# A change to a kernel

A Trainium2 kernel in raw Bass for eight cores. Each change is traced through the code before it is run; then its result is given, and at the end why.

## The inputs

From the reference program:

~~~python
kernel_name = 'mk_recurrent_d1_jaxref_2048_9c1908'
def setup_inputs(seed: int = 0):
    np.random.seed(seed)
    _w = jnp.asarray
    def _L0_attn_setup():
        import jax, jax.numpy as jnp
        import numpy as np
        B, T, FEATS, HEAD = (2, 2048, 2048, 16)
        DIM_HEAD = FEATS // HEAD
        EPS = float(jnp.finfo(jnp.float32).eps)
        def _rms_norm(u, g):
            return u * jax.lax.rsqrt(jnp.mean(u * u, axis=-1, keepdims=True) + EPS) * g
        key = jax.random.key(seed)
        kx, kw = jax.random.split(key)
        x = jax.random.normal(kx, (B, T, FEATS), dtype=jnp.float32)
        W = jax.random.normal(kw, (FEATS, FEATS), dtype=jnp.float32) / np.sqrt(FEATS)
        g1 = jnp.ones((DIM_HEAD,), dtype=jnp.float32)
        g2 = jnp.ones((DIM_HEAD,), dtype=jnp.float32)
        g3 = jnp.ones((DIM_HEAD,), dtype=jnp.float32)
        return {'x': x, 'W': W, 'g1': g1, 'g2': g2, 'g3': g3}
    _L0_attn_in = _L0_attn_setup()
    def _L0_ffn_setup():
        import jax, jax.numpy as jnp
        import numpy as np
        HIDDEN = 2048
        INTER = 8192
        B, S = (4, 1024)
        def _qmatmul(x, w_int8, scale):
            y = jnp.einsum('bsh,ho->bso', x, w_int8.astype(x.dtype))
            return y * scale
        key = jax.random.key(seed)
        ks = jax.random.split(key, 7)
        x = jax.random.normal(ks[0], (B, S, HIDDEN), dtype=jnp.float32)
        w_gate = jax.random.randint(ks[1], (HIDDEN, INTER), -128, 128, dtype=jnp.int32).astype(jnp.int8)
        w_up = jax.random.randint(ks[2], (HIDDEN, INTER), -128, 128, dtype=jnp.int32).astype(jnp.int8)
        w_down = jax.random.randint(ks[3], (INTER, HIDDEN), -128, 128, dtype=jnp.int32).astype(jnp.int8)
        s_gate = jax.random.uniform(ks[4], (INTER,), dtype=jnp.float32) * 0.02 + 0.001
        s_up = jax.random.uniform(ks[5], (INTER,), dtype=jnp.float32) * 0.02 + 0.001
        s_down = jax.random.uniform(ks[6], (HIDDEN,), dtype=jnp.float32) * 0.02 + 0.001
        return {'x': x, 'w_gate': w_gate, 'w_up': w_up, 'w_down': w_down, 's_gate': s_gate, 's_up': s_up, 's_down': s_down}
    _L0_ffn_in = _L0_ffn_setup()
    _d = {
        "L0_attn_x": _L0_attn_in["x"],
        "L0_attn_W": _L0_attn_in["W"],
        "L0_attn_g1": _L0_attn_in["g1"],
        "L0_attn_g2": _L0_attn_in["g2"],
        "L0_attn_g3": _L0_attn_in["g3"],
        "L0_ffn_w_gate": _L0_ffn_in["w_gate"],
        "L0_ffn_w_up": _L0_ffn_in["w_up"],
        "L0_ffn_w_down": _L0_ffn_in["w_down"],
        "L0_ffn_s_gate": _L0_ffn_in["s_gate"],
        "L0_ffn_s_up": _L0_ffn_in["s_up"],
        "L0_ffn_s_down": _L0_ffn_in["s_down"],
    }
    _x0 = _d["L0_attn_x"]
    _d["L0_attn_x"] = jax.random.normal(jax.random.fold_in(jax.random.key(seed), 1), (4, 2048, 2048), dtype=_x0.dtype)
    del _x0
    return _d
~~~

## The kernel

This version passes the check below. Parts that the changes do not touch are left out, as marked.

~~~python
import numpy as np
import ml_dtypes
import concourse.bass as bass
import concourse.mybir as mybir
from concourse.bass_utils import run_bass_kernel_spmd
from contextlib import ExitStack
F32 = mybir.dt.float32
BF16 = mybir.dt.bfloat16
I8 = mybir.dt.int8
AF = mybir.ActivationFunctionType
AX = mybir.AxisListType
ALU = mybir.AluOpType
KB = 1024
NTB = 16
NH = 16
NT = 2048
NC = 2048
ITOT = 8192
SEMAPHORES = (
    "ident_in", "small_in", "consts_set", "gq_set",
    "x_in0", "x_in1", "x_in2", "x_in3", "x_hi0", "x_hi1", "x_hi2", "x_hi3", "xT_in0", "xT_in1",
    "first_in0", "first_in1", "first_in2", "first_gate", "first_up", "first_tanh", "first_gated", "first_fused",
# ... lines 23 to 32 left out
def build():
    nc = bass.Bass("TRN2", target_bir_lowering=False)
    x_in = nc.dram_tensor("x_in", [NT, NC], F32, kind="ExternalInput")
    wt_in = nc.dram_tensor("wt_in", [NC, NC], F32, kind="ExternalInput")
    ws_in = nc.dram_tensor("ws_in", [NC, NC], F32, kind="ExternalInput")
    gs_in = nc.dram_tensor("gs_in", [128, 132], F32, kind="ExternalInput")
    gr_in = nc.dram_tensor("gr_in", [1, 256], F32, kind="ExternalInput")
    wgu_in = nc.dram_tensor("wgu_in", [64, 128, 2, 16, 128], I8, kind="ExternalInput")
    wd_in = nc.dram_tensor("wd_in", [64, 128, 4, 512], I8, kind="ExternalInput")
    sd_in = nc.dram_tensor("sd_in", [1, NC], F32, kind="ExternalInput")
    id_in = nc.dram_tensor("id_in", [128, 128], BF16, kind="ExternalInput")
    out_hbm = nc.dram_tensor("out", [1024, NC], F32, kind="ExternalOutput")
    s_dram = nc.dram_tensor("s_dram", [1024, NC], BF16, kind="Internal")
    base = (nc.sbuf_base + 31) & ~31
    def sb(name, shape, dtype, off):
        return nc.alloc_sbuf_tensor_at(name, shape, dtype, offset=base + off)
# ... lines 49 to 51 left out
    E = sb("E", [128, 24, 1024], BF16, 96 * KB)
    fuse_a = sb("fuse_a", [128, 4, 1024], BF16, 192 * KB)
    fuse_b = sb("fuse_b", [128, 2, 1024], BF16, 202 * KB + 864)
    XS = sb("XS", [128, 2560], BF16, 202 * KB + 864)
# ... lines 56 to 105 left out
    with ExitStack() as ctx:
        PS = ctx.enter_context(nc.psum_tensor("PS", [128, 4096], F32))
        sem = {n: ctx.enter_context(nc.semaphore(n)) for n in SEMAPHORES}
# ... lines 109 to 111 left out
        wt_ld = [ctx.enter_context(nc.semaphore(f"wt_in{i}")) for i in range(8)]
        ws_ld = [ctx.enter_context(nc.semaphore(f"ws_in{i}")) for i in range(16)]
        wgu_ld = [ctx.enter_context(nc.semaphore(f"wgu_in{i}")) for i in range(4)]
        wd_ld = [ctx.enter_context(nc.semaphore(f"wd_in{i}")) for i in range(8)]
        xr_ld = [ctx.enter_context(nc.semaphore(f"xr_in{i}")) for i in range(4)]
        sb_ld = [ctx.enter_context(nc.semaphore(f"sb_in{i}")) for i in range(4)]
        o_st = [ctx.enter_context(nc.semaphore(f"out_st{i}")) for i in range(4)]
# ... lines 119 to 121 left out
        UNITS = ([(tb, q) for q in range(4) for tb in range(4)]
                 + [(tb, q) for tb in range(4, 14) for q in range(4)]
                 + [(14, 0), (14, 1), (15, 0), (15, 1), (14, 2), (14, 3), (15, 2), (15, 3)])
        def unit_bank(i):
            return 512 * ((i + 2) % 6)
        def x_place(tb):
            return tb if tb < 4 else tb % 2
        def x_landed(tb):
            return 16 if tb < 4 else 16 * ((tb - 4) // 2 + 2)
        def last_unit(tb):
            return max(i for i, (tile, q) in enumerate(UNITS) if tile == tb)
        def turn_bank(tb, grp):
            return (2 + 4 * (tb == 1) + grp) % 8
        SLOTS = 24
        def row_block(row):
            return (row + 8) % 16
        def slot_of(s):
            if s < 16:
                return 8 + s // 2, 8 * (s % 2)
            return s - 16, 0
        def column_blocks(s):
            rb, first = slot_of(s)
            if not first:
                return (0, 4)
            return (12, 8) if rb < 12 else (12,)
        def e_slot(h, row):
            return (16 * h + row) % 24
        def first_bank(b, up):
            return 512 * ((6, 0, 4)[b] + up)
        EARLY = 19
        Y_SLOT = (8, 9, 10, 11, 12, 13, 14, 15, 16, 17, 19, 20, 22, 23)
        FILL = (1, 1, 3, 1, 3, 3, 3, 3, 2, 2, 2, 2, 1, 1, 1, 1, 1, 1, 0, 0, 0, 0, 0, 0)
        FILL_0 = (8,) * 2 + (3, 3, 2) * 4 + (2,) * 4 + (1,) * 4 + (2,) * 2
        SUMS = {17: (8, 9, 10, 11), 18: (0, 1), 19: (2,), 20: (3, 4), 21: (5,), 22: (6, 7)}
        def unit_in(h):
            return h + 1
        def U(e):
            return (1, 3, 5)[e] if e < 3 else e + 3
        LATE = EARLY + 3
        def wgu_place(blk):
            return 2 + blk % 2 if blk < 11 else blk % 4
        def wgu_loads(blk):
            return sum(wgu_place(b) == wgu_place(blk) for b in range(blk + 1))
        def fuse_at(blk):
            if blk < 4:
                return fuse_a[:, blk, :]
            if blk < 6:
                return fuse_c[:, blk - 4, :]
            if blk == 10:
                return fuse_e[:, :]
            if blk == 63:
                return fuse_b[:, 0, :]
            return fuse_d[:, {6: 5, 7: 7, 8: 1, 9: 3, 11: 0, 12: 2, 13: 4, 14: 6}.get(blk, blk - 7), :]
        def early_bank(e):
            return 512 * {0: 6, 17: 0}.get(e, 4)
        def late_bank(u):
            return 1024 * ((u - LATE) % 4)
        def down_bank(rt):
            return 512 * ((rt + 4) % 8)
        WS_ORDER = tuple(range(2, 15)) + (1, 15, 0)
        def ws_half(fc, half):
            if fc == 1:
                return fuse_b[:, half, :]
            if 2 <= fc < 7 or fc == 15:
                return rn[:, 2 * min(fc, 7) + half, 1024:2048]
            return ws[fc - 7 if fc else 8][:, 1024 * half:1024 * (half + 1)]
        @block.tensor
        def pe(t):
            t.wait_ge(sem["ident_in"], 16)
            def turn_xn(tb, grp):
                if tb % 2 and grp < 2:
                    t.wait_ge(sem["xn_half"], tb // 2 + 1)
                else:
                    t.wait_ge(sem["xn_set"], tb + 1)
                if tb >= 2:
                    t.wait_ge(sem["xnT_set"], grp + (1 if tb == 2 else 7))
                ofs = 512 * turn_bank(tb, grp)
                for kk in range(4):
# ... lines 200 to 204 left out
                mm.then_inc(sem["xn_turned"], 1)
            def first_matmuls(b, up, half):
                ofs = first_bank(b, up) + 256 * half
                for k in range(16):
                    if b == 0 and up == 0 and k % 4 == 0:
                        grp = k // 4
                        if half == 0 and grp < 2:
                            t.wait_ge(sem["xnT_set"], 5 + grp)
                        elif half == 0:
                            t.wait_ge(sem["xnT_copied"], grp - 1)
                        elif grp < 2:
                            t.wait_ge(sem["xnT_copied"], 3 + grp)
                        else:
                            t.wait_ge(sem["xnT_set"], 9 + grp)
                    mm = t.matmul(PS[:, ofs:ofs + 256], wgu_first[b][:, up, k, :],
                                  xnT_lo[:, k, 256 * half:256 * (half + 1)],
                                  start=(k == 0), stop=(k == 15))
                if half:
                    mm.then_inc(sem["first_up" if up else "first_gate"], 1)
            for tb in range(2):
                for grp in range(4):
# ... lines 226 to 237 left out
            for up in range(2):
                for k in range(16):
                    mm = t.matmul(PS[:, first_bank(2, up):first_bank(2, up) + 512],
                                  wgu_first[2][:, up, k, :], xnT_lo[:, k, 0:512],
                                  start=(k == 0), stop=(k == 15))
                mm.then_inc(sem["first_up" if up else "first_gate"], 1)
            def unit(i, a, b):
                tb, q = UNITS[i]
                if a == 0:
                    if tb >= 4:
                        t.wait_ge(xT_ld[tb % 2], 16 * ((tb - 4) // 2 + 1))
                    if i in (2, 3):
                        t.wait_ge(sem["first_fused"], 3)
                    elif i in (4, 5):
                        t.wait_ge(sem["first_fused"], 2)
                    if i >= 6:
                        t.wait_ge(sem["rn_set"], i - 5)
                pofs = unit_bank(i)
                for k in range(a, b):
                    if tb == 0 and k % 8 == 0:
                        t.wait_ge(wt_ld[2 * q + k // 8], 16)
                    lhsT = (xnT_lo[:, k, 128 * tb:128 * (tb + 1)] if tb < 8
                            else xnT_t[tb % 2][:, k, :])
                    mm = t.matmul(PS[:, pofs:pofs + 512], lhsT,
                                  whT[:, k, 512 * q:512 * (q + 1)],
                                  start=(k == 0), stop=(k == 15))
# ... lines 264 to 272 left out
            def y_matmul(h, m):
                row, n = divmod(m, 2)
                if n == 0:
                    t.wait_ge(sem["z_set"], 16 * h + row + 1)
                if m == 0:
                    t.wait_ge(sem["fbc_set"], h + 1)
                mm = t.matmul(PS[:, 3072 + 512 * n:3584 + 512 * n],
                              rn[:, h, 128 * row_block(row):128 * (row_block(row) + 1)],
                              E[:, e_slot(h, row), 512 * n:512 * (n + 1)],
                              start=(row == 0), stop=(row == 15))
                if m == 31:
                    mm.then_inc(sem["y_done"], 1)
            def early_matmul(e, m):
                blk, half = divmod(U(e), 2)
                up, k = divmod(m, 16)
                pofs = early_bank(e) + 512 * up
                if m == 0:
                    t.wait_ge(wgu_ld[wgu_place(blk)], 16 * wgu_loads(blk))
                    if e == 0:
                        t.wait_ge(sem["first_fused"], 2)
                    elif e == 1:
                        t.wait_ge(sem["rn_set"], 64)
                    elif e <= 16:
                        t.wait_ge(sem["cs_kept"], e - 1)
                        t.wait_ge(sem["cs_copied"], e - 1)
                    elif e == 18:
                        t.wait_ge(sem["cs_kept"], NH)
                        t.wait_ge(sem["cs_copied"], NH)
                elif m == 16:
                    if 2 <= e <= 16:
                        t.wait_ge(sem["frow_set"], e - 1)
                    elif e == 18:
                        t.wait_ge(sem["frow_set"], NH)
                mm = t.matmul(PS[:, pofs:pofs + 512], wgu[wgu_place(blk)][:, up, k, :],
                              xnT_lo[:, k, 512 * half:512 * (half + 1)],
                              start=(k == 0), stop=(k == 15))
                if m == 15:
                    mm.then_inc(sem["early_gate"], 1)
                elif m == 31:
                    mm.then_inc(sem["early_up"], 1)
            def y_row(h, row):
                for n in range(2):
                    y_matmul(h, 2 * row + n)
            def turn_f(h):
                t.wait_ge(sem["f_set"], h + 1)
                t.wait_ge(sem["early_fused"], h + 2)
                t.matmul(PS[0:16, 2560:2688], f_hl[:, :], ident[:, :],
                         start=True, stop=True).then_inc(sem["f_turned"], 1)
            def spread_f(h):
                t.wait_ge(sem["frow_set"], h + 1)
                if h >= 1:
                    t.wait_ge(sem["y_set"], h)
                else:
                    t.wait_ge(sem["sel_set"], 1)
                for jb in range(8):
                    mm = t.matmul(PS[:, 3072 + 128 * jb:3072 + 128 * (jb + 1)], sel[:, jb, :],
                                  frow[:, :], start=True, stop=True)
                mm.then_inc(sem["f_spread"], 1)
            t.wait_ge(sem["consts_set"], 3)
            for h in range(NH):
                t.wait_ge(sem["rnTq_set"], h + 1)
                fill = 0
                for s in range(SLOTS):
                    if h == 0 and s < 2:
                        t.wait_ge(sem["rn_set"], 60 + 2 * s)
                    if SLOTS * h + s >= 2:
# ... lines 339 to 346 left out
                    if h >= 1:
                        if h >= 2 and s < 2:
                            y_row(h - 2, 14 + s)
                        if s == 2:
                            turn_f(h - 1)
                        elif s == 3:
                            spread_f(h - 1)
                        for m in range(fill, fill + FILL[s]):
                            early_matmul(unit_in(h), m)
                        fill += FILL[s]
                        if s in Y_SLOT:
                            y_row(h - 1, Y_SLOT.index(s))
                    else:
                        for m in range(fill, fill + FILL_0[s]):
                            early_matmul(m // 32, m % 32)
                        fill += FILL_0[s]
                    if s == 17:
                        t.wait_ge(sem["early_gated"], unit_in(h) + 1 if h >= 1 else 2)
                    for jb in SUMS.get(s, ()):
                        if jb < 8:
                            parts = [E[:, e_slot(h, row), 128 * jb:128 * (jb + 1)]
                                     for row in range(8)]
                        else:
                            parts = [XS[:, 512 * row + 128 * (jb - 8):512 * row + 128 * (jb - 7)]
                                     for row in range(4)]
                        for i, part in enumerate(parts):
                            mm = t.matmul(PS[:, 2048 + jb:2049 + jb], part, ones_c[:, :],
                                          start=(i == 0), stop=(i == len(parts) - 1))
                        if jb == 7:
                            mm.then_inc(sem["cs_done"], 1)
            y_row(NH - 2, 14)
            y_row(NH - 2, 15)
            t.wait_ge(sem["exp_done"], SLOTS * NH - 1)
            for m in range(32):
                if m == 4:
                    turn_f(NH - 1)
                elif m == 12:
                    spread_f(NH - 1)
                early_matmul(17, m)
            for row in range(2):
                y_row(NH - 1, row)
            t.wait_ge(sem["exp_done"], SLOTS * NH)
            for m in range(32):
                early_matmul(18, m)
                if m % 8 == 7:
                    y_row(NH - 1, 2 + m // 8)
            t.wait_ge(sem["early_fused"], EARLY - 1)
            for tb, part in ([(0, WS_ORDER[:14]), (1, WS_ORDER[:14]), (0, WS_ORDER[14:]),
                              (1, WS_ORDER[14:])] + [(tb, WS_ORDER) for tb in range(2, 8)]):
                pofs = (tb % 2) * 2048
                if tb == 1:
                    t.wait_ge(sem["early_fused"], EARLY)
                    t.wait_ge(sem["y_set"], NH)
                elif tb >= 2:
                    t.wait_ge(sem["s_staged"], tb - 1)
                for fc in part:
                    if tb == 0:
                        if 2 <= fc <= 11:
# ... lines 405 to 407 left out
                    for n in range(4):
                        mm = t.matmul(
                            PS[:, pofs + 512 * n:pofs + 512 * (n + 1)],
                            lhsT, ws_half(fc, n // 2)[:, 512 * (n % 2):512 * (n % 2 + 1)],
                            start=(fc == WS_ORDER[0]), stop=(fc == 0))
                    if fc == 0:
                        mm.then_inc(sem["s_done"], 1)
            for u in range(LATE, 128):
                blk, half = divmod(u, 2)
                pg = late_bank(u)
                w = wgu[wgu_place(blk)]
                if half == 0:
                    t.wait_ge(wgu_ld[wgu_place(blk)], 16 * wgu_loads(blk))
                if u == LATE:
                    t.wait_ge(sem["s_staged"], 7)
                elif u == LATE + 2:
                    t.wait_ge(sem["s_staged"], 8)
                elif u >= LATE + 4:
                    t.wait_ge(sem["fuse_set"], u - LATE - 3)
                for k in range(16):
                    t.matmul(PS[:, pg:pg + 512], w[:, 0, k, :],
                             xnT_lo[:, k, 512 * half:512 * (half + 1)],
                             start=(k == 0), stop=(k == 15))
                for k in range(16):
                    mm = t.matmul(PS[:, pg + 512:pg + 1024], w[:, 1, k, :],
                                  xnT_lo[:, k, 512 * half:512 * (half + 1)],
                                  start=(k == 0), stop=(k == 15))
                mm.then_inc(sem["gu_done"], 1)
            for oc in range(4):
                for q in range(12):
                    grp = 16 * oc + q
                    t.wait_ge(wd_ld[grp % 8], 16 * (grp // 8 + 1))
                    for rt in range(8):
                        if grp == 0:
                            t.wait_ge(sem["fuse_set"], 125 - LATE + rt // 2)
                        elif q == 0:
                            t.wait_ge(sem["dn_scaled"], 8 * (oc - 1) + rt + 1)
                        for u in range(4):
                            mm = t.matmul(PS[:, down_bank(rt):down_bank(rt) + 512],
                                          fuse_at(4 * q + u)[:, 128 * rt:128 * (rt + 1)],
                                          wdb[grp % 8][:, u, :],
                                          start=(q == 0 and u == 0), stop=False)
                        if rt == 7:
                            mm.then_inc(sem["dn_group"], 1)
                for rt in range(8):
                    for q in range(12, 16):
                        grp = 16 * oc + q
                        if rt == 0:
                            t.wait_ge(wd_ld[grp % 8], 16 * (grp // 8 + 1))
                            if grp == 15:
                                t.wait_ge(sem["fuse_set"], 128 - LATE)
                        for u in range(4):
                            mm = t.matmul(PS[:, down_bank(rt):down_bank(rt) + 512],
                                          fuse_at(4 * q + u)[:, 128 * rt:128 * (rt + 1)],
                                          wdb[grp % 8][:, u, :],
                                          start=False, stop=(q == 15 and u == 3))
                        if q == 15:
                            mm.then_inc(sem["dn_done"], 1)
                        elif rt == 7:
                            mm.then_inc(sem["dn_group"], 1)
        @block.vector
        def dve(v):
            def gains():
# ... lines 471 to 489 left out
            def stats(tb):
                for c in range(4):
                    if c == 0:
                        v.wait_ge(x_ld[x_place(tb)], x_landed(tb))
                    elif tb < 4 and c == 2:
                        v.wait_ge(x_hi[tb], 16)
                    v.bn_stats(ln_part[tb % 2][:, c, :],
# ... lines 497 to 504 left out
            def copy_xnT(tb, grp):
                ofs = 512 * turn_bank(tb, grp)
                v.wait_ge(sem["xn_turned"], 4 * tb + grp + 1)
                v.tensor_copy(xnT_lo[:, 4 * grp:4 * (grp + 1), 128 * tb:128 * (tb + 1)],
                              PS[:, ofs:ofs + 512]).then_inc(sem["xnT_set"], 1)
            def first_gate(b):
                ofs = first_bank(b, 0)
                v.wait_ge(sem["first_tanh"], b + 1)
                if b:
                    v.wait_ge(sem["first_fused"], b)
                v.scalar_tensor_tensor(
                    w_sq[1][:, :], w_sq[0][:, :], 1.0, PS[:, ofs:ofs + 512],
                    ALU.add, ALU.mult).then_inc(sem["first_gated"], 1)
            def first_product(b):
                ofs = first_bank(b, 1)
                v.wait_ge(sem["first_gated"], b + 1)
                v.wait_ge(sem["first_up"], b + 1)
                v.scalar_tensor_tensor(
                    fuse_at(b)[:, 0:512], PS[:, ofs:ofs + 512],
                    hgu[:, b:b + 1], w_sq[1][:, :],
                    ALU.mult, ALU.mult).then_inc(sem["first_fused"], 1)
            def sums(i):
                v.wait_ge(sem["w_sq"], i + 1)
                v.reduce_sum(rmsS[i % 2][:, :],
                             bass.AP(w_sq[i % 2], 0, [[512, 128], [128, 4], [1, 128]]),
                             axis=AX.X).then_inc(sem["w_red"], 1)
            def norm(i):
                tb, q = UNITS[i]
                v.wait_ge(sem["w_rs"], 2 * i + 2)
                v.tensor_tensor(
                    bass.AP(rn, 4 * q * 2048 + tb * 128, [[32768, 128], [2048, 4], [1, 128]]),
                    bass.AP(PS, unit_bank(i), [[4096, 128], [128, 4], [1, 128]]),
                    bass.AP(rsv[i % 2], 0, [[8, 128], [1, 4], [0, 128]]),
                    ALU.mult).then_inc(sem["rn_set"], 1)
# ... lines 539 to 554 left out
            def turned_and_scaled(h):
                v.wait_ge(rnT_ld[h % 2], 16 * (h // 2 + 1))
                v.tensor_scalar_mul(rnTq[h % 2][:, :, :], rnT[h % 2][:, :, :],
                                    gv[:, 2:3]).then_inc(sem["rnTq_set"], 1)
            def row_sums(h):
                v.wait_ge(sem["exp_done"], SLOTS * (h + 1))
                v.wait_ge(sem["cs_kept"], h + 1)
                v.wait_ge(sem["cs_copied"], h + 1)
                v.tensor_add(Sc[:, :], S1[h % 2][:, :], S2[h % 2][:, :]).then_inc(sem["s_all"], 1)
                v.wait_ge(sem["s_all"], h + 1)
                v.reciprocal(rS[h % 2][:, :], Sc[:, :]).then_inc(sem["rs_set"], 1)
                v.wait_ge(sem["rs_set"], h + 1)
                if h >= 1:
                    v.wait_ge(sem["f_turned"], h)
                v.tensor_copy(f_hl[:, 0:8], rS[h % 2][:, 0:8]).then_inc(sem["f_high"], 1)
                v.wait_ge(sem["f_high"], h + 1)
                v.tensor_sub(f_hl[:, 8:16], rS[h % 2][:, 0:8],
                             f_hl[:, 0:8]).then_inc(sem["f_set"], 1)
            def rows_of_f(h):
                v.wait_ge(sem["f_turned"], h + 1)
                if h >= 1:
                    v.wait_ge(sem["f_spread"], h)
                v.tensor_copy(frow[:, :], PS[0:16, 2560:2688]).then_inc(sem["frow_set"], 1)
            def keep_f(h):
                v.wait_ge(sem["f_spread"], h + 1)
                if h >= 1:
                    v.wait_ge(sem["z_set"], 16 * h)
                v.tensor_copy(f_bc[:, :], PS[:, 3072:4096]).then_inc(sem["fbc_set"], 1)
            def scale_row(h, row):
                if row == 0:
                    v.wait_ge(sem["fbc_set"], h + 1)
                rb = row_block(row)
                v.scalar_tensor_tensor(
                    E[:, e_slot(h, row), :], f_bc[:, :], rS[h % 2][:, rb:rb + 1],
                    E[:, e_slot(h, row), :], ALU.add, ALU.mult).then_inc(sem["z_set"], 1)
            def result(h):
                v.wait_ge(sem["y_done"], h + 1)
                v.tensor_scalar_mul(rn[:, h, 0:1024], PS[:, 3072:4096],
                                    gv[:, 3:4]).then_inc(sem["y_set"], 1)
            def early_gate(e):
                pofs = early_bank(e)
                v.wait_ge(sem["early_tanh"], e + 1)
                if e >= 1:
                    v.wait_ge(sem["early_fused"], e)
                v.scalar_tensor_tensor(
                    early_g[:, :], early_e[:, :], 1.0, PS[:, pofs:pofs + 512],
                    ALU.add, ALU.mult).then_inc(sem["early_gated"], 1)
            def early_product(e):
                blk, half = divmod(U(e), 2)
                pofs = early_bank(e) + 512
                v.wait_ge(sem["early_gated"], e + 1)
                v.wait_ge(sem["early_up"], e + 1)
                v.scalar_tensor_tensor(
                    fuse_at(blk)[:, 512 * half:512 * (half + 1)], PS[:, pofs:pofs + 512],
                    hgu[:, blk:blk + 1], early_g[:, :],
                    ALU.mult, ALU.mult).then_inc(sem["early_fused"], 1)
            for i in range(64):
                sums(i)
                if i >= 1:
                    norm(i - 1)
                if i % 4 == 3 and 7 <= i < 55:
                    stats((i - 7) // 4 + 4)
                if i == 62:
# ... lines 618 to 622 left out
            for h in range(NH):
                if h >= 1:
# ... lines 625 to 629 left out
                    for row in range(5):
                        scale_row(h - 1, row)
                    early_gate(unit_in(h))
                    for row in range(5, 10):
                        scale_row(h - 1, row)
                else:
                    early_gate(0)
                    early_product(0)
                if h + 1 < NH:
                    if h >= 1:
                        v.wait_ge(sem["att_done"], SLOTS * h)
                    turned_and_scaled(h + 1)
                if h >= 1:
                    for row in range(10, 12):
                        scale_row(h - 1, row)
                    early_product(unit_in(h))
                    for row in range(12, 15):
                        scale_row(h - 1, row)
                else:
                    early_gate(1)
                    early_product(1)
                v.wait_ge(sem["cs_done"], h + 1)
                v.tensor_copy(S2[h % 2][:, 0:8], PS[:, 2048:2056]).then_inc(sem["cs_kept"], 1)
                v.tensor_tensor(S2[h % 2][:, 12:16], PS[:, 2056:2060], S2[h % 2][:, 12:16],
                                ALU.add).then_inc(sem["cs_copied"], 1)
                if h >= 1:
                    scale_row(h - 1, 15)
            row_sums(NH - 1)
            result(NH - 2)
            rows_of_f(NH - 1)
            keep_f(NH - 1)
            for row in range(2):
                scale_row(NH - 1, row)
            for e in (17, 18):
                early_gate(e)
                early_product(e)
                for row in range(6 * (e - 17) + 2, 6 * (e - 16) + 2):
                    scale_row(NH - 1, row)
            for row in range(14, 16):
                scale_row(NH - 1, row)
            result(NH - 1)
            for tb in range(8):
                v.wait_ge(sem["s_done"], tb + 1)
                if tb >= 2:
                    v.wait_ge(s_st[tb % 2], 16 * (tb // 2))
                v.tensor_copy(s_stage[tb % 2][:, :],
                              PS[:, (tb % 2) * 2048:(tb % 2) * 2048 + 2048]).then_inc(sem["s_staged"], 1)
            for u in range(LATE, 128):
                blk, half = divmod(u, 2)
                pu = late_bank(u) + 512
                v.wait_ge(sem["gu_done"], u - LATE + 1)
                v.wait_ge(sem["silu_set"], u - LATE + 1)
                if u == 78:
                    v.wait_ge(s_st[0], 64)
                    v.wait_ge(s_st[1], 64)
                v.scalar_tensor_tensor(
                    fuse_at(blk)[:, 512 * half:512 * (half + 1)], PS[:, pu:pu + 512],
                    suv[:, blk:blk + 1], silu_t[u % 2][:, :],
                    ALU.mult, ALU.mult).then_inc(sem["fuse_set"], 1)
            v.wait_ge(sem["sd_in"], 16)
            def span(i):
                return (0, 512) if i < 31 else (256 * (i - 31), 256 * (i - 30))
            def scale_bank(i):
                oc, rt = divmod(min(i, 31), 8)
                a, b = span(i)
                v.wait_ge(sem["dn_done"], min(i, 31) + 1)
                if i >= 2:
                    v.wait_ge(sem["dn_out"], i - 1)
                v.tensor_tensor(dsc[i % 2][:, a:b], PS[:, down_bank(rt) + a:down_bank(rt) + b],
                                sd_bc[:, 512 * oc + a:512 * oc + b],
                                ALU.mult).then_inc(sem["dn_scaled"], 1)
# ... lines 701 to 714 left out
            for i in range(33):
                if i == 31:
                    scale_bank(32)
                elif i < 30 and i % 8 != 7:
                    scale_bank(i + 1)
                gate_and_add(i)
                if i == 30 or i < 30 and i % 8 == 7:
                    scale_bank(i + 1)
        @block.scalar
        def act(s):
# ... lines 725 to 756 left out
            def root(i):
                s.wait_ge(sem["w_red"], i + 1)
                if i >= 2:
                    s.wait_ge(sem["rn_set"], i - 1)
                s.activation(rsv[i % 2][:, 0:4], rmsS[i % 2][:, :], AF.Ln, bias=eps[:, 1:2],
                             scale=1.0).then_inc(sem["w_rs"], 1)
                s.wait_ge(sem["w_rs"], 2 * i + 1)
                s.activation(rsv[i % 2][:, 0:4], rsv[i % 2][:, 0:4], AF.Exp, bias=0.0,
                             scale=-0.5).then_inc(sem["w_rs"], 1)
            def copy_xnT(tb, grp):
                ofs = 512 * turn_bank(tb, grp)
                s.wait_ge(sem["xn_turned"], 4 * tb + grp + 1)
                s.copy(xnT_lo[:, 4 * grp:4 * (grp + 1), 128 * tb:128 * (tb + 1)],
                       PS[:, ofs:ofs + 512]).then_inc(sem["xnT_copied"], 1)
# ... lines 771 to 786 left out
            for i in range(64):
                pofs = unit_bank(i)
                s.wait_ge(sem["w_done"], i + 1)
                if i >= 2:
                    s.wait_ge(sem["w_red"], i - 1)
                else:
                    s.wait_ge(sem["first_fused"], 3)
                s.activation(w_sq[i % 2][:, :], PS[:, pofs:pofs + 512], AF.Square,
                             bias=0.0, scale=128.0 ** -0.5).then_inc(sem["w_sq"], 1)
                if i >= 1:
                    root(i - 1)
                if i % 4 == 1 and 9 <= i < 57:
                    normalize((i - 9) // 4 + 4)
            s.wait_ge(sem["shift_set"], 2)
            def early_tanh(e):
                blk, pofs = U(e) // 2, early_bank(e)
                s.wait_ge(sem["early_gate"], e + 1)
                if e >= 1:
                    s.wait_ge(sem["early_gated"], e)
                s.activation(early_e[:, :], PS[:, pofs:pofs + 512], AF.Tanh, bias=0.0,
                             scale=hsg[:, blk:blk + 1]).then_inc(sem["early_tanh"], 1)
            for h in range(NH):
                for sl in range(SLOTS):
                    rb, first = slot_of(sl)
                    scores = PS[:, 1024 * (sl % 2):1024 * (sl % 2 + 1)]
                    s.wait_ge(sem["att_done"], SLOTS * h + sl + 1)
                    if first:
                        total = S2[h % 2][:, rb:rb + 1]
                        if h >= 1 and sl == 1:
                            s.wait_ge(sem["cs_done"], h)
                        if rb < 12:
                            dst = XS[:, 512 * (rb - 8):512 * (rb - 8) + 1024]
                        else:
                            scores = PS[:, 1024 * (sl % 2):1024 * (sl % 2) + 512]
                            dst = scores
                    else:
                        dst, total = E[:, e_slot(h, (rb + 8) % 16), :], S1[h % 2][:, rb:rb + 1]
                    s.activation(dst, scores, AF.Exp, bias=shift[:, 1:2], scale=1.0,
                                 accum_out=total).then_inc(sem["exp_done"], 1)
                    if h == 0 and sl == 0:
                        root(63)
                    if h == 0 and sl in (3, 14):
                        early_tanh(sl // 8)
                    elif h >= 1 and sl == 7:
                        early_tanh(unit_in(h))
            for e in range(17, EARLY):
                early_tanh(e)
            for u in range(LATE, 128):
                blk, i = u // 2, u - LATE
                pg = late_bank(u)
                s.wait_ge(sem["gu_done"], i + 1)
                if i >= 2:
                    s.wait_ge(sem["fuse_set"], i - 1)
                s.activation(silu_t[u % 2][:, :], PS[:, pg:pg + 512], AF.Silu,
                             bias=0.0, scale=sgv[:, blk:blk + 1]).then_inc(sem["silu_set"], 1)
            for i in range(33):
                a, b = (0, 512) if i < 31 else (256 * (i - 31), 256 * (i - 30))
                s.wait_ge(sem["dn_scaled"], i + 1)
                if i >= 2:
# ... lines 846 to 849 left out
        def sp_queue(y):
            def load_x(tb):
                y.dma_start(out=x_t[x_place(tb)][:, :],
                            in_=x_in[128 * tb:128 * (tb + 1), :]).then_inc(x_ld[x_place(tb)], 16)
# ... lines 854 to 860 left out
            for tb in range(4, NTB):
# ... lines 862 to 864 left out
                y.dma_start_transpose(
                    out=(xnT_lo[:, :, 128 * tb:128 * (tb + 1)] if tb < 8
                         else xnT_t[tb % 2][:, :, :]),
                    in_=xn_t[tb % 2][:, :]).then_inc(xT_ld[tb % 2], 16)
                if tb + 2 < NTB:
                    load_x(tb + 2)
            y.wait_ge(sem["rn_set"], 59)
            def turn(h):
                y.dma_start_transpose(
                    out=rnT[h % 2][:, :, :], in_=rn[:, h, :]).then_inc(rnT_ld[h % 2], 16)
# ... lines 875 to 884 left out
            y.wait_ge(s_st[1], 64)
            y.wait_ge(sem["gu_done"], 128 - LATE)
            y.dma_start(out=sd_bc[:, :],
                        in_=bass.AP(sd_in, 0, [[0, 128], [1, 2048]])).then_inc(sem["sd_in"], 16)
            def load_x_and_s(i):
                oc, rt = divmod(i, 8)
                y.dma_start(out=xr_t[i % 4][:, :],
                            in_=x_in[128 * rt:128 * (rt + 1),
                                     512 * oc:512 * (oc + 1)]).then_inc(xr_ld[i % 4], 16)
                y.dma_start(out=s_sb[i % 4][:, :],
                            in_=s_dram[128 * rt:128 * (rt + 1),
                                       512 * oc:512 * (oc + 1)]).then_inc(sb_ld[i % 4], 16)
            for i in range(4):
                load_x_and_s(i)
            for i in range(33):
                oc, rt = divmod(min(i, 31), 8)
                a, b = (0, 512) if i < 31 else (256 * (i - 31), 256 * (i - 30))
                y.wait_ge(sem["dn_out"], i + 1)
                y.dma_start(out=out_hbm[128 * rt:128 * (rt + 1), 512 * oc + a:512 * oc + b],
                            in_=outs_t[min(i, 31) % 4][:, a:b]).then_inc(o_st[min(i, 31) % 4], 16)
                if i + 4 < 32:
                    load_x_and_s(i + 4)
            for i in range(4):
                y.wait_ge(o_st[i], 128 if i < 3 else 144)
        @block.gpsimd
        def pool(g):
# ... lines 911 to 922 left out
            for i in range(8):
# ... lines 924 to 926 left out
                g.dma_start(out=whT[:, 8 * kh:8 * kh + 8, 512 * q:512 * (q + 1)],
                            in_=wt_in[1024 * kh:1024 * (kh + 1),
                                      512 * q:512 * (q + 1)].rearrange(
                                "(k p) c -> p k c", k=8)).then_inc(wt_ld[i], 16)
            def load_wgu(blk):
                if blk >= 2:
                    g.wait_ge(wgu_ld[wgu_place(blk)], 16 * (wgu_loads(blk) - 1))
                g.dma_start(out=wgu[wgu_place(blk)][:, :, :, :],
                            in_=wgu_in[blk, :, :, :, :]).then_inc(wgu_ld[wgu_place(blk)], 16)
            def load_ws(fc):
                for half in range(2):
                    g.dma_start(out=ws_half(fc, half),
                                in_=ws_in[128 * fc:128 * (fc + 1),
                                          1024 * half:1024 * (half + 1)]).then_inc(ws_ld[fc], 16)
            g.wait_ge(xT_ld[1], 96)
            load_wgu(0)
            g.wait_ge(sem["att_done"], 1)
            load_wgu(1)
            g.wait_ge(sem["early_up"], 1)
            load_wgu(2)
            for i in range(7):
                g.wait_ge(sem["early_up"], 2 * i + 1 if i else 2)
                load_wgu(i + 3)
                g.wait_ge(sem["y_set"], 2 * i + 2)
                if i >= 2:
                    load_ws(i)
            g.wait_ge(sem["early_up"], 15)
            load_wgu(10)
            g.wait_ge(sem["att_done"], SLOTS * (NH - 1))
            load_ws(7)
            load_ws(9)
            g.wait_ge(sem["early_up"], 17)
            load_wgu(11)
            g.wait_ge(sem["att_done"], SLOTS * NH)
            load_ws(8)
            load_ws(10)
            g.wait_ge(sem["cs_done"], NH)
            load_ws(1)
            g.wait_ge(sem["y_done"], NH - 1)
            for fc in range(11, 15):
                load_ws(fc)
            g.wait_ge(sem["y_done"], NH)
            load_ws(15)
            load_ws(0)
            g.wait_ge(sem["s_done"], 8)
            for blk in range(12, 64):
                if blk >= 15:
                    g.wait_ge(sem["gu_done"], 2 * (blk - 14))
                load_wgu(blk)
            for grp in range(64):
                if grp < 8:
                    g.wait_ge(sem["gu_done"], 2 * (50 + grp // 2))
                else:
                    seen = grp - 7
                    g.wait_ge(sem["dn_group"], seen - seen // 16)
                    if seen % 16 == 0:
                        g.wait_ge(sem["dn_done"], seen // 2)
                    g.wait_ge(wd_ld[grp % 8], 16 * (grp // 8))
                g.dma_start(out=wdb[grp % 8][:, :, :],
                            in_=wd_in[grp, :, :, :]).then_inc(wd_ld[grp % 8], 16)
    return nc
_NC_CACHE = {}
def _get_nc():
    if "nc" not in _NC_CACHE:
        _NC_CACHE["nc"] = build()
    return _NC_CACHE["nc"]
def kernel(L0_attn_x, L0_attn_W, L0_attn_g1, L0_attn_g2, L0_attn_g3,
# ... lines 994 to 996 left out
    W = np.ascontiguousarray(np.asarray(L0_attn_W, dtype=np.float32))
# ... lines 998 to 1037 left out
~~~

## The check

Each version is built for the chip and then run in the instruction-level simulator with its race detector on. The run must end, and the outputs must be finite and agree with the reference within bounds. A version can fail by a data race, a semaphore race, a deadlock, NaN or inf, wrong values, a read of memory that it has not written, or a refusal by the build. The simulator fills memory that was never written with NaN and refuses most reads of bytes that still belong to an earlier tile.

## Change 1, to the kernel above

~~~diff
--- before.py
+++ after.py
@@ -148,13 +148,13 @@
             return (16 * h + row) % 24
         def first_bank(b, up):
             return 512 * ((6, 0, 4)[b] + up)
-        EARLY = 19
+        EARLY = 20
         Y_SLOT = (8, 9, 10, 11, 12, 13, 14, 15, 16, 17, 19, 20, 22, 23)
-        FILL = (1, 1, 3, 1, 3, 3, 3, 3, 2, 2, 2, 2, 1, 1, 1, 1, 1, 1, 0, 0, 0, 0, 0, 0)
-        FILL_0 = (8,) * 2 + (3, 3, 2) * 4 + (2,) * 4 + (1,) * 4 + (2,) * 2
+        FILL = (1, 1, 3, 1, 3, 3, 3, 3, 3, 2, 2, 2, 1, 1, 1, 1, 1, 0, 0, 0, 0, 0, 0, 0)
+        FILL_0 = (8,) * 2 + (4,) * 15 + (3, 2, 3, 3, 2, 3, 4)
         SUMS = {17: (8, 9, 10, 11), 18: (0, 1), 19: (2,), 20: (3, 4), 21: (5,), 22: (6, 7)}
         def unit_in(h):
-            return h + 1
+            return h + 2
         def U(e):
             return (1, 3, 5)[e] if e < 3 else e + 3
         LATE = EARLY + 3
@@ -162,6 +162,10 @@
             return 2 + blk % 2 if blk < 11 else blk % 4
         def wgu_loads(blk):
             return sum(wgu_place(b) == wgu_place(blk) for b in range(blk + 1))
+        def fuse_rows(blk, a, b):
+            if blk == 11 and b <= 512:
+                return XS[:, 2048 + a:2048 + b]
+            return fuse_at(blk)[:, a:b]
         def fuse_at(blk):
             if blk < 4:
                 return fuse_a[:, blk, :]
@@ -173,11 +177,11 @@
                 return fuse_b[:, 0, :]
             return fuse_d[:, {6: 5, 7: 7, 8: 1, 9: 3, 11: 0, 12: 2, 13: 4, 14: 6}.get(blk, blk - 7), :]
         def early_bank(e):
-            return 512 * {0: 6, 17: 0}.get(e, 4)
+            return 512 * {0: 6, 2: 6, 18: 0}.get(e, 4)
         def late_bank(u):
             return 1024 * ((u - LATE) % 4)
         def down_bank(rt):
-            return 512 * ((rt + 4) % 8)
+            return 512 * ((rt + 2 * ((124 - LATE) % 4)) % 8)
         WS_ORDER = tuple(range(2, 15)) + (1, 15, 0)
         def ws_half(fc, half):
             if fc == 1:
@@ -292,16 +296,18 @@
                         t.wait_ge(sem["first_fused"], 2)
                     elif e == 1:
                         t.wait_ge(sem["rn_set"], 64)
-                    elif e <= 16:
-                        t.wait_ge(sem["cs_kept"], e - 1)
-                        t.wait_ge(sem["cs_copied"], e - 1)
-                    elif e == 18:
+                    elif e == 2:
+                        t.wait_ge(sem["early_fused"], 1)
+                    elif e <= 17:
+                        t.wait_ge(sem["cs_kept"], e - 2)
+                        t.wait_ge(sem["cs_copied"], e - 2)
+                    elif e == 19:
                         t.wait_ge(sem["cs_kept"], NH)
                         t.wait_ge(sem["cs_copied"], NH)
                 elif m == 16:
-                    if 2 <= e <= 16:
-                        t.wait_ge(sem["frow_set"], e - 1)
-                    elif e == 18:
+                    if 3 <= e <= 17:
+                        t.wait_ge(sem["frow_set"], e - 2)
+                    elif e == 19:
                         t.wait_ge(sem["frow_set"], NH)
                 mm = t.matmul(PS[:, pofs:pofs + 512], wgu[wgu_place(blk)][:, up, k, :],
                               xnT_lo[:, k, 512 * half:512 * (half + 1)],
@@ -315,7 +321,7 @@
                     y_matmul(h, 2 * row + n)
             def turn_f(h):
                 t.wait_ge(sem["f_set"], h + 1)
-                t.wait_ge(sem["early_fused"], h + 2)
+                t.wait_ge(sem["early_fused"], h + 3)
                 t.matmul(PS[0:16, 2560:2688], f_hl[:, :], ident[:, :],
                          start=True, stop=True).then_inc(sem["f_turned"], 1)
             def spread_f(h):
@@ -382,17 +388,17 @@
                     turn_f(NH - 1)
                 elif m == 12:
                     spread_f(NH - 1)
-                early_matmul(17, m)
+                early_matmul(18, m)
             for row in range(2):
                 y_row(NH - 1, row)
             t.wait_ge(sem["exp_done"], SLOTS * NH)
             for m in range(32):
-                early_matmul(18, m)
+                early_matmul(19, m)
                 if m % 8 == 7:
                     y_row(NH - 1, 2 + m // 8)
             t.wait_ge(sem["early_fused"], EARLY - 1)
-            for tb, part in ([(0, WS_ORDER[:14]), (1, WS_ORDER[:14]), (0, WS_ORDER[14:]),
-                              (1, WS_ORDER[14:])] + [(tb, WS_ORDER) for tb in range(2, 8)]):
+            for tb, part in ([(0, WS_ORDER[:14]), (1, WS_ORDER[:12]), (0, WS_ORDER[14:]),
+                              (1, WS_ORDER[12:])] + [(tb, WS_ORDER) for tb in range(2, 8)]):
                 pofs = (tb % 2) * 2048
                 if tb == 1:
                     t.wait_ge(sem["early_fused"], EARLY)
@@ -444,7 +450,7 @@
                             t.wait_ge(sem["dn_scaled"], 8 * (oc - 1) + rt + 1)
                         for u in range(4):
                             mm = t.matmul(PS[:, down_bank(rt):down_bank(rt) + 512],
-                                          fuse_at(4 * q + u)[:, 128 * rt:128 * (rt + 1)],
+                                          fuse_rows(4 * q + u, 128 * rt, 128 * (rt + 1)),
                                           wdb[grp % 8][:, u, :],
                                           start=(q == 0 and u == 0), stop=False)
                         if rt == 7:
@@ -458,7 +464,7 @@
                                 t.wait_ge(sem["fuse_set"], 128 - LATE)
                         for u in range(4):
                             mm = t.matmul(PS[:, down_bank(rt):down_bank(rt) + 512],
-                                          fuse_at(4 * q + u)[:, 128 * rt:128 * (rt + 1)],
+                                          fuse_rows(4 * q + u, 128 * rt, 128 * (rt + 1)),
                                           wdb[grp % 8][:, u, :],
                                           start=False, stop=(q == 15 and u == 3))
                         if q == 15:
@@ -605,7 +611,7 @@
                 v.wait_ge(sem["early_gated"], e + 1)
                 v.wait_ge(sem["early_up"], e + 1)
                 v.scalar_tensor_tensor(
-                    fuse_at(blk)[:, 512 * half:512 * (half + 1)], PS[:, pofs:pofs + 512],
+                    fuse_rows(blk, 512 * half, 512 * (half + 1)), PS[:, pofs:pofs + 512],
                     hgu[:, blk:blk + 1], early_g[:, :],
                     ALU.mult, ALU.mult).then_inc(sem["early_fused"], 1)
             for i in range(64):
@@ -648,22 +654,25 @@
                 else:
                     early_gate(1)
                     early_product(1)
+                    early_gate(2)
                 v.wait_ge(sem["cs_done"], h + 1)
                 v.tensor_copy(S2[h % 2][:, 0:8], PS[:, 2048:2056]).then_inc(sem["cs_kept"], 1)
                 v.tensor_tensor(S2[h % 2][:, 12:16], PS[:, 2056:2060], S2[h % 2][:, 12:16],
                                 ALU.add).then_inc(sem["cs_copied"], 1)
                 if h >= 1:
                     scale_row(h - 1, 15)
+                else:
+                    early_product(2)
             row_sums(NH - 1)
             result(NH - 2)
             rows_of_f(NH - 1)
             keep_f(NH - 1)
             for row in range(2):
                 scale_row(NH - 1, row)
-            for e in (17, 18):
+            for e in (18, 19):
                 early_gate(e)
                 early_product(e)
-                for row in range(6 * (e - 17) + 2, 6 * (e - 16) + 2):
+                for row in range(6 * (e - 18) + 2, 6 * (e - 17) + 2):
                     scale_row(NH - 1, row)
             for row in range(14, 16):
                 scale_row(NH - 1, row)
@@ -683,7 +692,7 @@
                     v.wait_ge(s_st[0], 64)
                     v.wait_ge(s_st[1], 64)
                 v.scalar_tensor_tensor(
-                    fuse_at(blk)[:, 512 * half:512 * (half + 1)], PS[:, pu:pu + 512],
+                    fuse_rows(blk, 512 * half, 512 * (half + 1)), PS[:, pu:pu + 512],
                     suv[:, blk:blk + 1], silu_t[u % 2][:, :],
                     ALU.mult, ALU.mult).then_inc(sem["fuse_set"], 1)
             v.wait_ge(sem["sd_in"], 16)
@@ -825,11 +834,11 @@
                                  accum_out=total).then_inc(sem["exp_done"], 1)
                     if h == 0 and sl == 0:
                         root(63)
-                    if h == 0 and sl in (3, 14):
+                    if h == 0 and sl in (2, 10, 18):
                         early_tanh(sl // 8)
                     elif h >= 1 and sl == 7:
                         early_tanh(unit_in(h))
-            for e in range(17, EARLY):
+            for e in range(18, EARLY):
                 early_tanh(e)
             for u in range(LATE, 128):
                 blk, i = u // 2, u - LATE
@@ -971,11 +980,11 @@
             g.wait_ge(sem["s_done"], 8)
             for blk in range(12, 64):
                 if blk >= 15:
-                    g.wait_ge(sem["gu_done"], 2 * (blk - 14))
+                    g.wait_ge(sem["gu_done"], 2 * blk - LATE - 6)
                 load_wgu(blk)
             for grp in range(64):
                 if grp < 8:
-                    g.wait_ge(sem["gu_done"], 2 * (50 + grp // 2))
+                    g.wait_ge(sem["gu_done"], 122 - LATE + 2 * (grp // 2))
                 else:
                     seen = grp - 7
                     g.wait_ge(sem["dn_group"], seen - seen // 16)
~~~

### Trace

1. The diff, in order.
   - `EARLY` 19→20, so `LATE` goes from 22 to 23. `FILL` and `FILL_0` are re-spread. `unit_in(h)` becomes `h + 2`.
   - `fuse_rows` is new: columns 0..511 of block 11 go to `XS[:, 2048:2560]`.
   - `early_bank`: e=2 in banks 6/7, e=18 in 0/1. `down_bank` is expressed through `LATE`.
   - `early_matmul` waits, the `turn_f` wait, tail units 18/19, and the `WS_ORDER` split for tb=1.
   - Down matmuls, early product and late product go through `fuse_rows`.
   - DVE: `early_gate(2)` and `early_product(2)` join head 0; the tail runs (18, 19).
   - ACT: head 0 tanh at slots 2, 10, 18; the tail starts at 18.
   - Pool: only the `gu_done` thresholds for late `wgu` and `wd` loads.

2. Unit coverage. `U` gives 1, 3, 5, then 6..22 for e=3..19. The first blocks cover 0, 2, 4 and the late loop starts at 23, so every unit 0..127 appears once. u=23 has half 1 and skips its `wgu_ld` wait, but e=19 (unit 22, the same block 11) waited for that load on PE. Consistent.

3. Fill sums. `FILL`: 18 through s=7, 21 after s=8, 27 after s=11, 32 after s=16; 24 entries. `FILL_0`: 16 + 60 + 20 = 96 = 3 × 32; 24 entries. Head 0 issues e=0, 1, 2 whole; head h≥1 issues e=h+2; the tail issues 18 and 19.

4. Head 0, e=2. It begins at s=14 (64 matmuls done after s=13) in banks 6/7, which e=0 used. Does anything still read them? It waits `early_fused` 1; that product follows gate 0, which follows tanh 0, so both banks are drained. The next writer there is `spread_f(0)` at h=1, s=3, after `turn_f(0)`, which now waits `early_fused` 3. Ordered on both sides.

5. Head 0 progress. `early_gate` 3 is raised by m=79, at s=18 (76 after s=16, 79 after s=17). ACT runs `early_tanh(2)` after the exp of slot 18, with PE past those scores already. s=17 waits `early_gated` 2: gate 1's sixteen matmuls end at s=9 and its tanh runs at slot 10. `early_gate(2)` on DVE precedes the `cs_done` wait; it needs tanh 2 and product 1 (`early_fused` 2), and PE reaches the sums without it. `early_product(2)` needs `early_up` 3, raised at s=23. No cycle in head 0.

6. Heads 1 and 2. e=3 waits `cs_kept` 1 and `cs_copied` 1, which follow product 1 on DVE, so banks 4/5 are free; its m=16 falls at s=7, after `turn_f(0)` at s=2, and waits `frow_set` 1. e=3 and e=4 are units 6 and 7, block 3.

7. Are the `wgu` blocks loaded one head earlier? The Pool loop reads:
   `g.wait_ge(sem["early_up"], 2 * i + 1 if i else 2)`, `load_wgu(i + 3)`, `g.wait_ge(sem["y_set"], 2 * i + 2)`.
   i=0: `early_up` 2, load block 3, then `y_set` 2. i=1: `early_up` 3, load block 4. So block 3 arrives in time for head 1, but block 4 is not issued until `y_set` has reached 2. The change leaves these lines alone.

8. Who needs block 4 first? e=5: U(5)=8, block 4, half 0, place 2. At m=0 it executes `t.wait_ge(wgu_ld[wgu_place(blk)], 16 * wgu_loads(blk))`; blocks 0, 2 and 4 share place 2, so the value is 48. With `unit_in(h) = h + 2`, e=5 belongs to h=3. Under the old `h + 1` it belonged to h=4.

9. When can `y_set` reach 2? `result(h)` raises it after `y_done` ≥ h+1, so 2 needs `y_done` 2: the m=31 matmul of head 1. `Y_SLOT` has 14 entries, so h=2 issues rows 0..13 of head 1. Rows 14 and 15 come from `if h >= 2 and s < 2: y_row(h - 2, 14 + s)`, in h=3: row 14 at s=0 and row 15 at s=1.

10. PE in h=3, as printed:
   - s=0: `y_row(1, 14)`, then `for m in range(fill, fill + FILL[s])` with `FILL[0]` = 1, so `early_matmul(5, 0)`, which waits `wgu_ld[2]` ≥ 48.
   - s=1: `y_row(1, 15)`, whose last matmul raises `y_done` to 2.
   
   The s=0 wait precedes the s=1 matmul in PE's own stream. The chain is PE waits for block 4; Pool waits `y_set` 2; DVE's `result(1)` waits `y_done` 2; PE raises that only after the wait it is stuck on.

11. Could another increment break the cycle? In the printed code only `result` raises `y_set`, once per head, and only m=31 raises `y_done`. `wgu_ld[2]` rises by 16 per load; at this point blocks 0 and 2 give 32. Pool is a single in-order stream with no other path to `load_wgu(4)`. Nor does the position of `result` in the omitted DVE lines matter: it cannot pass before `y_done` 2. The Trainium skill's hang page names an unsatisfiable set of semaphore waits as a usual cause of a kernel-level hang, and this is one. In the old code the e=5 wait stood in h=4, after both rows of head 1 were issued in h=3, so `y_set` 2 was reachable.

12. Remaining places, briefly.
   - `XS[:, 2048:2560]` lies past `fuse_b` (4096 bytes). Its attention writer is the rb=11 exp, columns 1536..2559; the sums read only up to 2048. e=19 starts after `exp_done` 384, so that write is ordered. Tensors in the omitted allocation lines cannot be judged.
   - Down reads at rt=3 use b=512 and so take `XS`; rt=4 takes `fuse_d`, matching the writers.
   - `down_bank`: (124−23)%4 = 1 gives rt+2. The last late units sit at (127−23)%4 = 0, banks 0/1, reached by rt=6, 7, and units 124..126 precede in bank order. The `fuse_set` waits 125−LATE+rt//2 match that.
   - Pool `gu_done` for blk 15 is 30−29 = 1, i.e. unit 23, the last user of block 11's place. Sound.

13. Weighing. Bank and buffer orders through heads 0 to 2 close, so no earlier fault is met there. The cycle in h=3 is certain on every schedule, since it follows from program order on PE and Pool plus counted semaphores. Forecast: the run stops with PE at the block 4 load wait, Pool at `y_set` 2 and DVE held behind `y_done` 2.

Verdict before the run: it deadlocks (chance of passing: 3 in 100).

### Result

The version deadlocked.

~~~text
DeadlockException: Deadlock detected!
simulate(): machine quiescent with 5 timeline(s) still parked — deadlock:
  Core 0: DVE waits for PE, PE waits for PL, PL waits for DVE.
  Core 0: DVE is stuck at I-12460 (EventSemaphore, just before kernel.py:598): y_done (Sem156) is 1 and must be >= 2. PE I-2308 (Matmult, kernel.py:283) would add 1, but comes 9 instructions after I-2299, where PE is stuck; 14 more instructions would add to it.
  Core 0: PE is stuck at I-2299 (EventSemaphore, just before kernel.py:312): wgu_in2 (Sem203) is 32 and must be >= 48. PL I-15992 (DMACopy, kernel.py:943) would add 16, but comes 3 instructions after I-15989, where PL is stuck; 16 more instructions would add to it.
  Core 0: PL is stuck at I-15989 (EventSemaphore, just before kernel.py:943): y_set (Sem157) is 1 and must be >= 2. DVE I-12461 (TensorScalarPtr, kernel.py:598) would add 1, but comes 1 instruction after I-12460, where DVE is stuck; 14 more instructions would add to it.
  Core 0: ACT is stuck at I-14629 (EventSemaphore, just before kernel.py:833): att_done (Sem141) is 73 and must be >= 74. PE I-2305 (Matmult, kernel.py:348) would add 1, but comes 6 instructions after I-2299, where PE is stuck; 310 more instructions would add to it.
  Core 0: SP is stuck at I-15779 (EventSemaphore, just before kernel.py:882): att_done (Sem141) is 73 and must be >= 96. PE I-2305 (Matmult, kernel.py:348) would add 1, but comes 6 instructions after I-2299, where PE is stuck; 310 more instructions would add to it.
~~~

## Trying a fix

Steps 7 to 10 found this: PE at `wgu_in2` 32 of 48, Pool at `y_set` 1 of 2, DVE at `y_done` 1 of 2. Blocks 5 to 10 repeat it. Each load must precede the previous `y_set` wait, which only `load_ws` needs.

~~~diff
--- before.py
+++ after.py
@@ -957,9 +957,11 @@
                 g.wait_ge(sem["early_up"], 2 * i + 1 if i else 2)
                 load_wgu(i + 3)
-                g.wait_ge(sem["y_set"], 2 * i + 2)
-                if i >= 2:
-                    load_ws(i)
+                if i >= 3:
+                    g.wait_ge(sem["y_set"], 2 * i)
+                    load_ws(i - 1)
             g.wait_ge(sem["early_up"], 15)
             load_wgu(10)
+            g.wait_ge(sem["y_set"], 14)
+            load_ws(6)
             g.wait_ge(sem["att_done"], SLOTS * (NH - 1))
             load_ws(7)
~~~

Block i+4 now follows at most `y_set` 2i, reached in head 2i+1, and is first needed in head 2i+3. `early_up` still guards each reused place, and `load_ws(j)` still follows `y_set` 2j+2, so the upper halves of `rn` stay guarded. Later heads and the tail run for the first time; the main risk is an overlap of `XS[:, 2048:2560]` or an earlier `fuse_d` write with a left-out allocation. The printed counts close, so passing is likelier. Chance of passing: 84 in 100.

The patched version passed the check.

The pass confirms that the cycle is gone from every head and that the tail completes; the patched version was not run on a chip. The patch cures the fault: `load_wgu(4)` to `load_wgu(10)` move ahead of the wait that held them, and each `load_ws` keeps its count. It gives up no part of the change. That head 2i+1 reaches `y_set` 2i rests partly on the left-out place of `result`.

## Why change 1 failed

A load in an in-order queue may stand only behind counts that can be reached without any work that its consumer's engine issues after its wait for that load. Before the change `h + 1` started e=5 in head 4, after head 3 had issued the last rows of head 1, so the count ahead of the load was reachable. A chip would hang too: the waits are the kernel's own.

The trace in hindsight. The forecast was right, and steps 7 to 10 decide it. One sentence of step 12 is loose: "The last late units sit at (127−23)%4 = 0, banks 0/1, reached by rt=6, 7, and units 124..126 precede in bank order". Of the last four units only unit 127 sits in banks 0/1; units 124 to 126 sit in banks 2 to 7, which the down matmuls reach earlier, at rt=0 to 5. Its conclusion stands.

Step 12 left the neighbours of `XS` unjudged. The failing run stopped before the write to its tail by e=19. The patched version ran that write and the later reads, and the check found no clash there.

To carry over. When a change moves a consumer earlier, recheck the in-order queue that loads its operand: every wait ahead of that load must be reachable without work that the consumer's engine issues after its own wait.
